# A change to a kernel

A Trainium2 kernel in raw Bass. Each change is traced through the code before it is run; then its result is given, and at the end why.

## The inputs

From the reference program:

~~~python
kernel_name = 'mk_gnn_preln_d2_gnn_r64_dba9a5'
~~~

The reference program's inputs, by name, type and shape:

~~~text
x: float32 [100000, 16]
src: int32 [50000]
dst: int32 [50000]
edge_attr_16: float32 [50000, 16]
edge_attr_8: float32 [50000, 8]
L0_gnn_W1: float32 [8, 64]
L0_gnn_b1: float32 [64]
L0_gnn_W2: float32 [64, 256]
L0_gnn_b2: float32 [256]
L0_gnn_root: float32 [16, 16]
L0_gnn_bias: float32 [16]
L0_gnn_ln_w: float32 [16]
L0_gnn_ln_b: float32 [16]
L1_gnn_W_msg: float32 [16, 256]
L1_gnn_b_msg: float32 [256]
L1_gnn_W_attn: float32 [16, 256]
L1_gnn_b_attn: float32 [256]
~~~

## The kernel

This version passes the check below. Parts that the changes do not touch are left out, as marked.

~~~python
from contextlib import ExitStack
import concourse.bass as bass
from concourse import mybir
F32 = mybir.dt.float32
I32 = mybir.dt.int32
BF16 = mybir.dt.bfloat16
ALU = mybir.AluOpType
ACT = mybir.ActivationFunctionType
X = mybir.AxisListType.X
N = 100000
E = 50000
C = 16
P = 125
T = E // P
CT = 8
CE = CT * P
NCH = T // CT
NP = N // P
NS = NP // NCH
W = C * C
HID = 64
K8 = 8
ENDS = 2 * T
EP = 100
EG = ENDS // EP
SPLITC = E // 8 // (NCH // 2)
NB = 10
NN = NP // NB
EPS = 1e-5
SKIP = float(1 << 20)
BIG = 3.0e38
LINKS1 = 52
STEPS = NCH * 4
class Chain:
    def __init__(self, sem):
        self.sem, self.count, self.loop = sem, 0, None
    def next(self):
        self.count += 1
        if self.loop is None:
            return self.count
        i, first, per = self.loop
        return i * per + (self.count - first * per)
    def enter(self, i, first, per):
        self.loop = (i, first, per)
        self.start = self.count
    def leave(self, times):
        per = self.loop[2]
        assert self.count - self.start == per, (self.count, self.start, per)
        self.count = self.start + times * per
        self.loop = None
def gnn_kernel(nc, x, src_cols, dst, dst_cols, ends, end_cols, ea16T, ea8T, W1, b1, W2, b2, root, bias, ln_w, ln_b,
               Wm, bm, Wa, ba, ident, fold, out, part=2):
    agg_tab = nc.dram_tensor("agg_tab", [N, C + 1], F32, kind="Internal").ap()
    ft_tab = nc.dram_tensor("ft_tab", [N, C], F32, kind="Internal").ap()
    x1_tab = nc.dram_tensor("x1_tab", [N, C], F32, kind="Internal").ap()
    stack_tab = nc.dram_tensor("stack_tab", [6 * C, E], BF16, kind="Internal").ap()
    flag_tab = nc.dram_tensor("flag_tab", [E], F32, kind="Internal").ap()
    with ExitStack() as ctx:
        def sb(name, shape, dt=F32):
            return ctx.enter_context(nc.sbuf_tensor(name, shape, dt))
        def sem(name):
            return ctx.enter_context(nc.semaphore(name))
        def sem2(name):
            return [sem(f"{name}_even"), sem(f"{name}_odd")]
        hb = sb("hb", [P, NP * C])
        ident_sb = sb("ident_sb", [128, 128])
# ... lines 67 to 82 left out
        live_e = sb("live_e", [128, ENDS])
        idx_e = sb("idx_e", [EP, EG], I32)
        bound0 = sb("bound0", [C + 1, ENDS])
        bound1 = sb("bound1", [128, 3, 2, ENDS])
        ARENA = 26000
        arena = sb("arena", [128, ARENA])
        place = [0]
        def carve(rows, cols, dt=F32):
            words = cols if dt != BF16 else cols // 2
            a = arena[0:rows, place[0]:place[0] + words]
            place[0] += words
            assert place[0] <= ARENA, place[0]
            return a if dt == F32 else a.bitcast(dt)
# ... lines 96 to 117 left out
        place[0] = 0
# ... lines 119 to 132 left out
        place[0] = base
# ... lines 134 to 140 left out
        place[0] = 0
        src1 = [carve(P, CT, I32) for _ in range(2)]
        rows1 = [carve(P, CT * C).rearrange("p (t c) -> p t c", c=C) for _ in range(2)]
        h1 = [carve(P, CT * C).rearrange("p (t c) -> p t c", c=C) for _ in range(2)]
        sq1 = carve(P, CT * C).rearrange("p (t c) -> p t c", c=C)
# ... lines 146 to 148 left out
        dsb = [carve(P, CE, I32) for _ in range(2)]
        dc1 = [carve(P, 2 * CT).rearrange("p (k t) -> p k t", k=2) for _ in range(2)]
        sc1 = [carve(P, CT, I32) for _ in range(2)]
        base1 = place[0]
        Sm = [carve(P, CT * P).rearrange("p (t e) -> p t e", t=CT) for _ in range(2)]
        Lm = [carve(P, CT * P).rearrange("p (t e) -> p t e", t=CT) for _ in range(2)]
        En = [carve(P, 4 * W).rearrange("p (t m w) -> p t m w", t=2, m=2) for _ in range(4)]
        Mx = [carve(128, 4 * P).rearrange("p (h e) -> p h e", h=2) for _ in range(2)]
        MT = [carve(P, 2 * W).rearrange("p (t w) -> p t w", t=2) for _ in range(2)]
        dd = [carve(P, 2 * W).rearrange("p (t w) -> p t w", t=2) for _ in range(2)]
        ex = [carve(P, 2 * W).rearrange("p (t w) -> p t w", t=2) for _ in range(2)]
        lnd = carve(P, 2 * W).rearrange("p (t w) -> p t w", t=2)
        Rd = [carve(P, 2 * W).rearrange("p (t w) -> p t w", t=2) for _ in range(2)]
        at = carve(P, 2 * W).rearrange("p (t w) -> p t w", t=2)
        wv = [carve(P, 2 * W).rearrange("p (t w) -> p t w", t=2) for _ in range(2)]
        vr = [carve(P, 2 * C).rearrange("p (t c) -> p t c", t=2) for _ in range(2)]
        fts = [carve(P, CT * C).rearrange("p (t c) -> p t c", t=CT) for _ in range(2)]
        top1, place[0] = place[0] - 2 * CT * C, base1
        bm_m, bm_x, bm_c, bm_w, bm_a, bm_r = (carve(128, 2 * ENDS).rearrange("p (h e) -> p h e", h=2) for _ in range(6))
        bm_nf, bm_sf = (carve(128, ENDS) for _ in range(2))
        end_ft = carve(EP, EG * C).rearrange("p (g c) -> p g c", g=EG)
        fin = [carve(P, NN * C) for _ in range(3)]
        assert place[0] <= top1
        bank = [ctx.enter_context(nc.psum_tensor(f"bank{i}", [128, 512], F32)) for i in range(8)]
        s_const = sem("s_const")
        s_dload = sem("s_dload")
# ... lines 175 to 216 left out
        l1_in = sem2("l1_in")
        l1_got = sem2("l1_got")
        l1_gate = sem("l1_gate")
        l1_ones = sem("l1_ones")
        l1_pre = sem("l1_pre")
        l1_A = sem("l1_A")
        l1_e = sem("l1_e")
        l1_T = sem("l1_T")
        l1_M = sem("l1_M")
        l1_MT = sem("l1_MT")
        l1_MTc = sem("l1_MTc")
        l1_B = sem("l1_B")
        l1_d = sem("l1_d")
        l1_ex = sem("l1_ex")
        l1_D = sem("l1_D")
        l1_ln = sem("l1_ln")
        l1_R = sem("l1_R")
        l1_w = sem("l1_w")
        l1_F = sem("l1_F")
        l1_Fc = sem("l1_Fc")
        l1_put = sem2("l1_put")
        b_d = sem("b_d")
        b_x = sem("b_x")
# ... lines 240 to 245 left out
        f_out = [sem(f"f_out{k}") for k in range(3)]
        def wait_pos(eng, s, value):
            if not (isinstance(value, int) and value <= 0):
                eng.wait_ge(s, value)
        def valid(i, k):
            return not isinstance(i, int) or 0 <= 8 * i + k < STEPS
        def run_slots(eng, slot):
            for k in range(8):
                slot(0, k)
            with eng.Fori(1, STEPS // 8) as i:
                for k in range(8):
                    slot(i, k)
            for k in range(4):
                slot(STEPS // 8, k)
        block = ctx.enter_context(nc.Block())
        def bcast_rows(ap, rows, cols):
            return ap.rearrange("(a n) -> a n", a=1).broadcast_to([rows, cols])
        x_part = x.rearrange("(p n) c -> p (n c)", p=P)
        @block.sync
        def _(sp):
# ... lines 266 to 288 left out
            def load(i, b):
                c = 2 * i + b
                if not (isinstance(i, int) and i == 0):
                    sp.wait_ge(l0_msg, c - 1)
                    sp.wait_ge(l0_seg, c - 1)
                sp.dma_start(src0[b], src_cols[:, bass.ds(c * CT, CT)]).then_inc(l0_in[b], 16)
                sp.dma_start(ea8[b], ea8T[:, bass.ds(c * CE, CE)]).then_inc(l0_in[b], 16)
                sp.dma_start(dstb[b], bcast_rows(dst[bass.ds(c * CE, CE)], P, CE)).then_inc(l0_in[b], 16)
                sp.dma_start(xin[b][:, CT:, :].rearrange("p t c -> p (t c)"),
                             x_part[:, bass.ds(c * NS * C, NS * C)]).then_inc(l0_in[b], 16)
                if b == 1:
                    if not (isinstance(i, int) and i == 0):
# ... lines 301 to 305 left out
            with sp.Fori(1, NCH // 2) as i:
                load(i, 0)
                load(i, 1)
            sp.wait_ge(l0_put[0], 128 * (NCH // 2))
            sp.wait_ge(l0_put[1], 128 * (NCH // 2))
            sp.wait_ge(l0_end, 16 * EG)
            sp.wait_ge(l0_rootc, NCH)
            sp.wait_ge(sp_out, 96 * (NCH // 2))
            for k in range(NB):
                if k >= 2:
# ... lines 316 to 322 left out
                return
            sp.wait_ge(n_x1, NB)
            sp.wait_ge(n_out, 16 * NB)
            def load1(i, b):
                c = 2 * i + b
                if not (isinstance(i, int) and i == 0):
                    sp.wait_ge(l1_F, 4 * (c - 1))
                sp.dma_start(src1[b], src_cols[:, bass.ds(c * CT, CT)]).then_inc(l1_in[b], 16)
                sp.dma_start(stk[b][0:6 * C, :], stack_tab[:, bass.ds(c * CE, CE)]).then_inc(l1_in[b], 16)
                sp.dma_start(flg[b], bcast_rows(flag_tab[bass.ds(c * CE, CE)], 128, CE)).then_inc(l1_in[b], 16)
                sp.dma_start(dsb[b], bcast_rows(dst[bass.ds(c * CE, CE)], P, CE)).then_inc(l1_in[b], 16)
            load1(0, 0)
            load1(0, 1)
            with sp.Fori(1, NCH // 2) as i:
                load1(i, 0)
                load1(i, 1)
            sp.wait_ge(l1_put[0], 128 * (NCH // 2))
            sp.wait_ge(l1_put[1], 128 * (NCH // 2))
            sp.wait_ge(b_put, 16 * EG)
            for k in range(NB + 2):
                if k < NB:
# ... lines 344 to 358 left out
            def gather(i, b):
                pool.wait_ge(l0_in[b], 64 * (i + 1))
                pool.sem_inc(l0_gate, 1)
                for t in range(CT):
                    pool.indirect_dma_start(out=xin[b][:, t, :], out_offset=None, in_=x,
                                            in_offset=bass.IndirectOffsetOnAxis(ap=src0[b][:, t:t + 1], axis=0)
                                            ).then_inc(l0_got[b], 16)
            def scatter(i, b):
                pool.wait_ge(l0_segc, 2 * i + b + 1)
                pool.sem_inc(l0_gate, 1)
                for t in range(CT):
                    pool.indirect_dma_start(out=agg_tab, out_offset=bass.IndirectOffsetOnAxis(ap=sc0[b][:, t:t + 1], axis=0),
                                            in_=segs[b][:, t, :], in_offset=None,
                                            bounds_check=N - 1, oob_is_err=False).then_inc(l0_put[b], 16)
# ... lines 373 to 395 left out
            def gather1(i, b):
                c = 2 * i + b
                pool.wait_ge(l1_in[b], 64 * (i + 1))
                if not (isinstance(i, int) and i == 0):
                    pool.wait_ge(l1_pre, c - 1)
                pool.sem_inc(l1_gate, 1)
                for t in range(CT):
                    pool.indirect_dma_start(out=rows1[b][:, t, :], out_offset=None, in_=x1_tab,
                                            in_offset=bass.IndirectOffsetOnAxis(ap=src1[b][:, t:t + 1], axis=0)
                                            ).then_inc(l1_got[b], 16)
            def scatter1(i, b):
                pool.wait_ge(l1_Fc, 2 * i + b + 1)
                pool.sem_inc(l1_gate, 1)
                for t in range(CT):
                    pool.indirect_dma_start(out=ft_tab, out_offset=bass.IndirectOffsetOnAxis(ap=sc1[b][:, t:t + 1], axis=0),
                                            in_=fts[b][:, t, :], in_offset=None,
                                            bounds_check=N - 1, oob_is_err=False).then_inc(l1_put[b], 16)
# ... lines 413 to 427 left out
        def _(pe):
            pe.wait_ge(s_const, 16 * 28)
            pe.wait_ge(s_ones, 1)
            def weights(i, b, s):
                c = 2 * i + b
                if not (isinstance(i, int) and i == 0 and b == 0 and s < 2):
                    pe.wait_ge(l0_prod, 4 * c + s - 1)
                for k in range(2):
                    t = 2 * s + k
                    ins = pe.matmul(bank[s % 2][0:P, k * W:(k + 1) * W], hid[b][:, t * P:(t + 1) * P], w2_sb[:, :],
                                    start=True, stop=True)
                ins.then_inc(l0_w, 1)
# ... lines 440 to 493 left out
            def edge_weights(i, k):
                b, s = (k % 8) // 4, k % 4
                n = 8 * i + k
                if s == 0:
                    if isinstance(i, int):
                        pe.wait_ge(l1_in[b], 64 * (n // 8 + 1))
                    else:
                        pe.wait_ge(l1_in[b], 64 * (i + k // 8 + 1))
                for t in range(2):
                    wait_pos(pe, l1_e, 2 * n + t - 1)
                    pe.matmul(bank[t][0:P, :], stk[b][:, (2 * s + t) * P:(2 * s + t + 1) * P], wstack[:, :],
                              start=True, stop=True).then_inc(l1_A, 1)
            def slot(i, k):
                if valid(i, k):
                    edge_weights(i, k)
                k -= 1
                if valid(i, k):
                    n = 8 * i + k
                    pe.wait_ge(l1_e, 2 * n + 2)
                    wait_pos(pe, l1_M, n)
                    for t in range(2):
                        for h in range(2):
                            ins = pe.transpose(bank[2][:, (2 * h + t) * P:(2 * h + t + 1) * P],
                                               En[k % 4][:, t, 1, h * 128:(h + 1) * 128], ident_sb[0:P, 0:P])
                    ins.then_inc(l1_T, 1)
                if valid(i, k - 1):
                    n, q, b, s = 8 * i + k - 1, (k - 1) % 2, ((k - 1) % 8) // 4, (k - 1) % 4
                    pe.wait_ge(l1_M, n + 1)
                    wait_pos(pe, l1_MTc, n)
                    for t in range(2):
                        for h in range(2):
                            ins = pe.transpose(bank[3][0:P, (2 * t + h) * 128:(2 * t + h + 1) * 128],
                                               Mx[q][:, h, t * P:(t + 1) * P], ident_sb[:, :])
                    ins.then_inc(l1_MT, 1)
                    pe.wait_ge(l1_MTc, n + 1)
                    wait_pos(pe, l1_d, n)
                    if s == 0:
                        wait_pos(pe, l1_Fc, (n // 4 if isinstance(n, int) else 2 * i + (k - 1) // 4) - 1)
                    for t in range(2):
                        tt = 2 * s + t
                        pe.matmul(bank[4][0:P, t * W:(t + 1) * W], Lm[b][:, tt, :], MT[q][:, t, :], start=True, stop=True)
                        for h in range(2):
                            ins = pe.matmul(bank[7][:, b * 96 + h * 16 + 2 * tt:b * 96 + h * 16 + 2 * tt + 2],
                                            MT[q][:, t, h * 128:(h + 1) * 128], Lm[b][:, tt, 0:P:P - 1],
                                            start=True, stop=True)
                    ins.then_inc(l1_B, 1)
                if valid(i, k - 2):
                    n, q, b, s = 8 * i + k - 2, k % 2, ((k - 2) % 8) // 4, (k - 2) % 4
                    pe.wait_ge(l1_ex, n + 1)
                    wait_pos(pe, l1_ln, n)
                    for t in range(2):
                        tt = 2 * s + t
                        pe.matmul(bank[5][0:P, t * W:(t + 1) * W], Sm[b][:, tt, :], ex[q][:, t, :], start=True, stop=True)
                        for h in range(2):
                            ins = pe.matmul(bank[7][:, b * 96 + 32 + h * 16 + 2 * tt:b * 96 + 32 + h * 16 + 2 * tt + 2],
                                            ex[q][:, t, h * 128:(h + 1) * 128], Sm[b][:, tt, 0:P:P - 1],
                                            start=True, stop=True)
                    ins.then_inc(l1_D, 1)
                if valid(i, k - 3):
                    n, q, b, s = 8 * i + k - 3, (k - 3) % 2, ((k - 3) % 8) // 4, (k - 3) % 4
                    pe.wait_ge(l1_w, n + 1)
                    for t in range(2):
                        tt = 2 * s + t
                        pe.matmul(bank[6][0:P, b * 128 + tt * C:b * 128 + (tt + 1) * C], Sm[b][:, tt, :], vr[q][:, t, :],
                                  start=True, stop=True)
                        for h in range(2):
                            ins = pe.matmul(bank[7][:, b * 96 + 64 + h * 16 + 2 * tt:b * 96 + 64 + h * 16 + 2 * tt + 2],
                                            wv[q][:, t, h * 128:(h + 1) * 128], Sm[b][:, tt, 0:P:P - 1],
                                            start=True, stop=True)
                    ins.then_inc(l1_F, 1)
            run_slots(pe, slot)
            pe.wait_ge(b_q, 1)
            for g in range(EG):
                for h in range(2):
                    ins = pe.matmul(bank[0][0:EP, g * C:(g + 1) * C], bm_a[:, h, g * EP:(g + 1) * EP], fold_sb[:, :],
# ... lines 569 to 571 left out
        def _(act):
# ... lines 573 to 589 left out
            def chunk(i, b):
# ... lines 591 to 602 left out
                nc.scalar.activation(hT, bank[4][:, 0:256].rearrange("p (g e) -> p g e", g=2)[:, :, 0:P],
                                     ACT.Copy).then_inc(l0_htc, 1)
                act.wait_ge(l0_root, c + 1)
                nc.scalar.activation(rr[:, bass.ds(c * NS * C, NS * C)], bank[5][0:P, 0:NS * C],
                                     ACT.Copy).then_inc(l0_rootc, 1)
                act.wait_ge(l0_seg, c + 1)
                if not (isinstance(i, int) and i == 0):
                    act.wait_ge(l0_put[b], 128 * i)
                nc.scalar.activation(bound0[:, bass.ds(c * 2 * CT, 2 * CT)], bank[7][0:C + 1, 0:2 * CT], ACT.Copy)
                nc.scalar.activation(segs[b].rearrange("p t c -> p (t c)"), bank[6][0:P, 0:CT * (C + 1)],
                                     ACT.Copy).then_inc(l0_segc, 1)
                if b == 1:
                    act.wait_ge(sp_done, i + 1)
                    for j, k in enumerate((0, 0, 1, 1, 0, 2)):
                        act.dma_start(stack_tab[j * C:(j + 1) * C, :].rearrange("c (b n) -> (c b) n", b=8)
                                      [:, bass.ds(i * SPLITC, SPLITC)], spb[:, k, :]).then_inc(sp_out, 16)
            chunk(0, 0)
            chunk(0, 1)
# ... lines 621 to 624 left out
            nc.scalar.activation(end_seg.rearrange("p g c -> p (g c)"), bank[6][0:EP, 0:EG * (C + 1)],
                                 ACT.Copy).then_inc(l0_runc, 1)
            for k in range(NB):
                act.wait_ge(n_sq, k + 1)
# ... lines 629 to 641 left out
                act.wait_ge(n_out, 16 * (NB + 1))
            if part == 1:
                return
            def slot(i, k):
                if valid(i, k - 1):
                    n, q = 8 * i + k - 1, (k - 1) % 2
                    act.wait_ge(l1_MT, n + 1)
                    wait_pos(act, l1_B, n - 1)
                    nc.scalar.activation(MT[q], bank[3][0:P, :].rearrange("p (t w) -> p t w", t=2),
                                         ACT.Copy).then_inc(l1_MTc, 1)
                if valid(i, k - 2):
                    n, q = 8 * i + k - 2, k % 2
                    act.wait_ge(l1_d, n + 1)
                    wait_pos(act, l1_w, n - 1)
                    nc.scalar.activation(ex[q], dd[q], ACT.Exp).then_inc(l1_ex, 1)
                    act.wait_ge(l1_D, n + 1)
                    nc.scalar.activation(lnd, bank[5][0:P, :].rearrange("p (t w) -> p t w", t=2),
                                         ACT.Ln).then_inc(l1_ln, 1)
                    act.wait_ge(l1_ln, n + 1)
                    nc.scalar.activation(Rd[q], lnd, ACT.Exp, scale=-1.0).then_inc(l1_R, 1)
                if valid(i, k - 3) and (k - 3) % 4 == 3:
                    b = ((k - 3) % 8) // 4
                    c = 2 * i + (k - 3) // 4
                    act.wait_ge(l1_F, 4 * c + 4)
                    wait_pos(act, l1_put[b], 128 * (i + (k - 3) // 8))
                    nc.scalar.activation(bound1[:, :, :, bass.ds(c * 2 * CT, 2 * CT)],
                                         bank[7][:, b * 96:(b + 1) * 96].rearrange("p (m h e) -> p m h e", m=3, h=2),
                                         ACT.Copy)
                    nc.scalar.activation(fts[b].rearrange("p t c -> p (t c)"), bank[6][0:P, b * 128:(b + 1) * 128],
                                         ACT.Copy).then_inc(l1_Fc, 1)
            run_slots(act, slot)
            act.wait_ge(b_d, 1)
            nc.scalar.activation(bm_c[:, :, :], bm_c[:, :, :], ACT.Exp).then_inc(b_x, 1)
            nc.scalar.activation(bm_w[:, :, :], bm_w[:, :, :], ACT.Exp).then_inc(b_x, 1)
            act.wait_ge(b_f, 1)
            nc.scalar.activation(end_ft.rearrange("p g c -> p (g c)"), bank[0][0:EP, 0:EG * C],
                                 ACT.Copy).then_inc(b_fc, 1)
        @block.vector
        def _(dve):
            ch = Chain(s_dve)
            V = nc.vector
            def link(ins):
                ins.then_inc(s_dve, 1)
                dve.wait_ge(s_dve, ch.next())
            def rstd(y, v, t, total):
                link(V.tensor_scalar(v, total, 1.0 / C, EPS, ALU.mult, ALU.add))
                link(V.tensor_scalar(y.bitcast(I32), v.bitcast(I32), -0.5, 1597463007.0, ALU.mult, ALU.add))
                for _ in range(3):
                    link(V.scalar_tensor_tensor(t, y, -0.5, v, ALU.mult, ALU.mult))
                    link(V.tensor_tensor(t, t, y, ALU.mult))
                    link(V.scalar_tensor_tensor(y, t, 1.5, y, ALU.add, ALU.mult))
            def wide(a, rows):
                return a.rearrange("p (n a) -> p n a", a=1).broadcast_to([P, rows, C])
# ... lines 695 to 733 left out
            R = CT + NS
            def layernorm(xi, b_c):
                tot, v, y, t = (st[:, k, :] for k in range(4))
                link(V.tensor_reduce(tot, xi, X, ALU.add))
                link(V.tensor_scalar(tot, tot, -1.0 / C, None, ALU.mult))
                link(V.tensor_tensor(xi, xi, wide(tot, R), ALU.add))
                link(V.tensor_tensor(sq, xi, xi, ALU.mult))
                link(V.tensor_reduce(tot, sq, X, ALU.add))
                rstd(y, v, t, tot)
                link(V.tensor_tensor(sq, xi, wide(y, R), ALU.mult))
# ... lines 744 to 789 left out
            ch.leave(NCH // 2 - 1)
            dve.wait_ge(l0_segc, NCH)
            link(V.tensor_tensor(bound0[:, :], bound0[:, :], live_e[0:C + 1, :], ALU.mult))
            V.tensor_tensor_scan(bound0[:, :], same_e[0:C + 1, :], bound0[:, :], 0.0, ALU.mult, ALU.add
                                 ).then_inc(l0_run, 1)
            for k in range(NB):
# ... lines 796 to 804 left out
                link(V.tensor_scalar(tot, tot, -1.0 / C, None, ALU.mult))
                V.tensor_tensor(nt, nt, wide(tot, NN), ALU.add).then_inc(n_sq, 1)
                dve.wait_ge(n_sqd, k + 1)
                link(V.tensor_reduce(tot, nq, X, ALU.add))
# ... lines 809 to 814 left out
                V.tensor_tensor(z, nt, hb[:, k * NN * C:(k + 1) * NN * C].rearrange("p (n c) -> p n c", c=C),
                                ALU.add).then_inc(n_z, 1)
                dve.wait_ge(n_z, k + 1)
            if part == 1:
# ... lines 819 to 823 left out
            def prelude(i, b):
                c = 2 * i + b
                xi = rows1[b]
                dve.wait_ge(l1_got[b], 128 * (i + 1))
                tot, v, y, t = (st1[:, j, :] for j in range(4))
                link(V.tensor_reduce(tot, xi, X, ALU.add))
                link(V.tensor_scalar(tot, tot, -1.0 / C, None, ALU.mult))
                link(V.tensor_tensor(xi, xi, wide(tot, CT), ALU.add))
                link(V.tensor_tensor(sq1, xi, xi, ALU.mult))
                link(V.tensor_reduce(tot, sq1, X, ALU.add))
                rstd(y, v, t, tot)
                link(V.tensor_tensor(sq1, xi, wide(y, CT), ALU.mult))
                V.tensor_scalar(h1[b], sq1, 0.0, None, ALU.max)
                link(V.tensor_copy(dc1[b], col_f[:, bass.ds(c, 1), :, :].rearrange("p a k t -> p (a k) t")))
                wait_pos(dve, l1_F, 4 * (c - 1))
                wait_pos(dve, l1_put[b], 128 * i)
                V.tensor_copy(sc1[b], col_i[:, bass.ds(c, 1), :].rearrange("p a t -> p (a t)"))
                for t in range(CT):
                    d = dsb[b][:, t * P:(t + 1) * P]
                    V.tensor_scalar(Sm[b][:, t, :], d, dc1[b][:, 0, t:t + 1], None, ALU.is_equal)
                    ins = V.tensor_scalar(Lm[b][:, t, :], d, dc1[b][:, 0, t:t + 1], dc1[b][:, 1, t:t + 1],
                                          ALU.is_equal, ALU.mult)
                ins.then_inc(l1_pre, 1)
                dve.wait_ge(l1_pre, c + 1)
            def slot(i, k):
                if valid(i, k) and k % 4 == 0:
                    if isinstance(i, int):
                        prelude((2 * i + k // 4) // 2, k // 4)
                    else:
                        prelude(i, k // 4)
                if valid(i, k):
                    n, b, s = 8 * i + k, k // 4, k % 4
                    for t in range(2):
                        dve.wait_ge(l1_A, 2 * n + t + 1)
                        V.tensor_tensor(En[k % 4][:, t, :, :].rearrange("p m (i o) -> p m i o", o=C),
                                        bank[t][0:P, :].rearrange("p (m i o) -> p m i o", m=2, o=C),
                                        h1[b][:, 2 * s + t, :].rearrange("p (m i o) -> p m i o", m=1, o=1)
                                        .broadcast_to([P, 2, C, C]), ALU.mult).then_inc(l1_e, 1)
                if valid(i, k - 1):
                    n, b, s, q = 8 * i + k - 1, ((k - 1) % 8) // 4, (k - 1) % 4, (k - 1) % 2
                    dve.wait_ge(l1_T, n + 1)
                    wait_pos(dve, l1_MT, n - 1)
                    for h in range(2):
                        ins = V.tensor_tensor_scan(Mx[q][:, h, :], flg[b][:, 2 * s * P:(2 * s + 2) * P],
                                                   bank[2][:, h * 2 * P:(h + 1) * 2 * P], 0.0, ALU.min, ALU.max)
                    ins.then_inc(l1_M, 1)
                if valid(i, k - 2):
                    n, q = 8 * i + k - 2, k % 2
                    dve.wait_ge(l1_B, n + 1)
                    wait_pos(dve, l1_ex, n - 1)
                    V.tensor_tensor(dd[q], En[(k - 2) % 4][:, :, 1, :],
                                    bank[4][0:P, :].rearrange("p (t w) -> p t w", t=2), ALU.subtract).then_inc(l1_d, 1)
                if valid(i, k - 3):
                    n, q = 8 * i + k - 3, (k - 3) % 2
                    dve.wait_ge(l1_R, n + 1)
                    wait_pos(dve, l1_F, n - 1)
                    link(V.tensor_tensor(at, ex[q], Rd[q], ALU.mult))
                    link(V.tensor_tensor(wv[q], at, En[(k - 3) % 4][:, :, 0, :], ALU.mult))
                    V.tensor_reduce(vr[q], wv[q].rearrange("p t (i o) -> p t o i", i=C), X, ALU.add).then_inc(l1_w, 1)
            for k in range(8):
                slot(0, k)
            with dve.Fori(1, STEPS // 8) as i:
                ch.enter(i, 1, LINKS1)
                for k in range(8):
                    slot(i, k)
            ch.leave(STEPS // 8 - 1)
            for k in range(4):
                slot(STEPS // 8, k)
            dve.wait_ge(l1_Fc, NCH)
            V.tensor_scalar(bm_nf, live_e[:, :], 2.0, -1.0, ALU.mult, ALU.add)
            link(V.tensor_scalar(bm_sf, same_e[:, :], 2.0, -1.0, ALU.mult, ALU.add))
# ... lines 895 to 914 left out
            for k in range(NB):
                dve.wait_ge(f_in[k % 3], 16 * (k // 3 + 1))
                V.tensor_tensor(fin[k % 3], fin[k % 3], hb[:, k * NN * C:(k + 1) * NN * C], ALU.add).then_inc(f_sum, 1)
_OUTS = [((N, C), 'float32')]
PART = 2
def kernel(**inputs):
# ... lines 921 to 928 left out
    sent = {
# ... lines 930 to 937 left out
        "fold": _np.tile(_np.eye(C, dtype=_np.float32), (8, 1)),
    }
    arrays, args = {}, []
    for name, value in sent.items():
        value = _np.ascontiguousarray(value)
        arrays[f"in_{name}_dram"] = value
        args.append(nc.dram_tensor(f"in_{name}_dram", value.shape, _mybir.dt.from_np(value.dtype),
                                   kind="ExternalInput").ap())
    for i, (shape, dtype) in enumerate(_OUTS):
        args.append(nc.dram_tensor(f"out_{i}_dram", shape, _mybir.dt.from_np(_np.dtype(dtype)),
# ... lines 948 to 952 left out
~~~

## The check

Each version is built for the chip and then run in the instruction-level simulator with its race detector on. The run must end, and the outputs must be finite and agree with the reference within bounds. A version can fail by a data race, a semaphore race, a deadlock, NaN or inf, wrong values, a read of memory that it has not written, or a refusal by the build. The simulator fills memory that was never written with NaN and refuses most reads of bytes that still belong to an earlier tile.

## Change 1, to the kernel above

~~~diff
--- before.py
+++ after.py
@@ -55,6 +55,7 @@
     x1_tab = nc.dram_tensor("x1_tab", [N, C], F32, kind="Internal").ap()
     stack_tab = nc.dram_tensor("stack_tab", [6 * C, E], BF16, kind="Internal").ap()
     flag_tab = nc.dram_tensor("flag_tab", [E], F32, kind="Internal").ap()
+    row_tab = nc.dram_tensor("row_tab", [4, T, 2, W], F32, kind="Internal").ap()
     with ExitStack() as ctx:
         def sb(name, shape, dt=F32):
             return ctx.enter_context(nc.sbuf_tensor(name, shape, dt))
@@ -83,8 +84,7 @@
         live_e = sb("live_e", [128, ENDS])
         idx_e = sb("idx_e", [EP, EG], I32)
         bound0 = sb("bound0", [C + 1, ENDS])
-        bound1 = sb("bound1", [128, 3, 2, ENDS])
-        ARENA = 26000
+        ARENA = 27400
         arena = sb("arena", [128, ARENA])
         place = [0]
         def carve(rows, cols, dt=F32):
@@ -152,23 +152,30 @@
         base1 = place[0]
         Sm = [carve(P, CT * P).rearrange("p (t e) -> p t e", t=CT) for _ in range(2)]
         Lm = [carve(P, CT * P).rearrange("p (t e) -> p t e", t=CT) for _ in range(2)]
-        En = [carve(P, 4 * W).rearrange("p (t m w) -> p t m w", t=2, m=2) for _ in range(4)]
+        En = [carve(P, 4 * W).rearrange("p (t m w) -> p t m w", t=2, m=2) for _ in range(8)]
         Mx = [carve(128, 4 * P).rearrange("p (h e) -> p h e", h=2) for _ in range(2)]
         MT = [carve(P, 2 * W).rearrange("p (t w) -> p t w", t=2) for _ in range(2)]
         dd = [carve(P, 2 * W).rearrange("p (t w) -> p t w", t=2) for _ in range(2)]
         ex = [carve(P, 2 * W).rearrange("p (t w) -> p t w", t=2) for _ in range(2)]
-        lnd = carve(P, 2 * W).rearrange("p (t w) -> p t w", t=2)
+        lnd = [carve(P, 2 * W).rearrange("p (t w) -> p t w", t=2) for _ in range(2)]
         Rd = [carve(P, 2 * W).rearrange("p (t w) -> p t w", t=2) for _ in range(2)]
         at = carve(P, 2 * W).rearrange("p (t w) -> p t w", t=2)
         wv = [carve(P, 2 * W).rearrange("p (t w) -> p t w", t=2) for _ in range(2)]
+        arow = [carve(2, 2 * W) for _ in range(2)]
         vr = [carve(P, 2 * C).rearrange("p (t c) -> p t c", t=2) for _ in range(2)]
         fts = [carve(P, CT * C).rearrange("p (t c) -> p t c", t=CT) for _ in range(2)]
         top1, place[0] = place[0] - 2 * CT * C, base1
-        bm_m, bm_x, bm_c, bm_w, bm_a, bm_r = (carve(128, 2 * ENDS).rearrange("p (h e) -> p h e", h=2) for _ in range(6))
+        rows4 = [carve(EP, EG * W).rearrange("p (g w) -> p g w", g=EG) for _ in range(4)]
+        bound1 = carve(128, 6 * ENDS).rearrange("p (m h e) -> p m h e", m=3, h=2)
+        bm_r = carve(128, 2 * ENDS).rearrange("p (h e) -> p h e", h=2)
         bm_nf, bm_sf = (carve(128, ENDS) for _ in range(2))
         end_ft = carve(EP, EG * C).rearrange("p (g c) -> p g c", g=EG)
+        assert place[0] <= top1
+        place[0] = base1
+        bm_m, bm_x, bm_c, bm_w, bm_a = (carve(128, 2 * ENDS).rearrange("p (h e) -> p h e", h=2) for _ in range(5))
+        assert place[0] <= base1 + 4 * EG * W
+        place[0] = base1
         fin = [carve(P, NN * C) for _ in range(3)]
-        assert place[0] <= top1
         bank = [ctx.enter_context(nc.psum_tensor(f"bank{i}", [128, 512], F32)) for i in range(8)]
         s_const = sem("s_const")
         s_dload = sem("s_dload")
@@ -217,6 +224,7 @@
         l1_in = sem2("l1_in")
         l1_got = sem2("l1_got")
         l1_gate = sem("l1_gate")
+        l1_sp = sem("l1_sp")
         l1_ones = sem("l1_ones")
         l1_pre = sem("l1_pre")
         l1_A = sem("l1_A")
@@ -233,6 +241,16 @@
         l1_R = sem("l1_R")
         l1_w = sem("l1_w")
         l1_F = sem("l1_F")
+        l1_S = sem("l1_S")
+        l1_L = sem("l1_L")
+        l1_ac = sem("l1_ac")
+        l1_rowd = sem2("l1_rowd")
+        l1_rowl = sem2("l1_rowl")
+        l1_rowa = sem2("l1_rowa")
+        b_in = sem("b_in")
+        b_row = sem("b_row")
+        b_T = sem("b_T")
+        b_Tc = sem("b_Tc")
         l1_Fc = sem("l1_Fc")
         l1_put = sem2("l1_put")
         b_d = sem("b_d")
@@ -249,14 +267,23 @@
                 eng.wait_ge(s, value)
         def valid(i, k):
             return not isinstance(i, int) or 0 <= 8 * i + k < STEPS
-        def run_slots(eng, slot):
+        def run_slots(eng, slot, chain=None, links=0):
+            turns = STEPS // 8
             for k in range(8):
                 slot(0, k)
-            with eng.Fori(1, STEPS // 8) as i:
+            with eng.Fori(1, turns - 1) as i:
+                if chain:
+                    chain.enter(i, 1, links)
                 for k in range(8):
                     slot(i, k)
-            for k in range(4):
-                slot(STEPS // 8, k)
+            if chain:
+                chain.leave(turns - 2)
+            for k in range(8):
+                slot(turns - 1, k)
+            for k in range(5):
+                slot(turns, k)
+        def both(a):
+            return a.rearrange("p (t w) -> p t w", t=2)
         block = ctx.enter_context(nc.Block())
         def bcast_rows(ap, rows, cols):
             return ap.rearrange("(a n) -> a n", a=1).broadcast_to([rows, cols])
@@ -323,19 +350,47 @@
                 return
             sp.wait_ge(n_x1, NB)
             sp.wait_ge(n_out, 16 * NB)
-            def load1(i, b):
-                c = 2 * i + b
-                if not (isinstance(i, int) and i == 0):
-                    sp.wait_ge(l1_F, 4 * (c - 1))
+            def load1(i, k):
+                c, b = 2 * i + k // 4, (k % 8) // 4
+                wait_pos(sp, l1_A, 8 * (c - 1))
+                sp.sem_inc(l1_sp, 1)
+                wait_pos(sp, l1_M, 4 * (c - 1))
+                sp.sem_inc(l1_sp, 1)
                 sp.dma_start(src1[b], src_cols[:, bass.ds(c * CT, CT)]).then_inc(l1_in[b], 16)
                 sp.dma_start(stk[b][0:6 * C, :], stack_tab[:, bass.ds(c * CE, CE)]).then_inc(l1_in[b], 16)
                 sp.dma_start(flg[b], bcast_rows(flag_tab[bass.ds(c * CE, CE)], 128, CE)).then_inc(l1_in[b], 16)
                 sp.dma_start(dsb[b], bcast_rows(dst[bass.ds(c * CE, CE)], P, CE)).then_inc(l1_in[b], 16)
+            def rows_of(m, i, k):
+                return row_tab[m, bass.ds(16 * i + 2 * k, 2), :, :].rearrange("t q w -> q t w")
+            def slot(i, k):
+                if k % 4 == 1 and valid(i, k + 3):
+                    load1(i, k + 3)
+                if valid(i, k - 3):
+                    n, q = 8 * i + k - 3, (k - 3) % 2
+                    sp.wait_ge(l1_d, n + 1)
+                    sp.sem_inc(l1_sp, 1)
+                    sp.dma_start(rows_of(0, i, k - 3), En[(k - 3) % 8][0:P:P - 1, :, 1, :]).then_inc(l1_rowd[q], 16)
+                    sp.dma_start(rows_of(1, i, k - 3), dd[q][0:P:P - 1, :, :]).then_inc(l1_rowd[q], 16)
+                if valid(i, k - 4):
+                    n, q = 8 * i + k - 4, k % 2
+                    sp.wait_ge(l1_ln, n + 1)
+                    sp.sem_inc(l1_sp, 1)
+                    sp.dma_start(rows_of(2, i, k - 4), lnd[q][0:P:P - 1, :, :]).then_inc(l1_rowl[q], 16)
+                if valid(i, k - 5):
+                    n, q = 8 * i + k - 5, (k - 5) % 2
+                    sp.wait_ge(l1_ac, n + 1)
+                    sp.sem_inc(l1_sp, 1)
+                    sp.dma_start(rows_of(3, i, k - 5), both(arow[q])).then_inc(l1_rowa[q], 16)
             load1(0, 0)
-            load1(0, 1)
-            with sp.Fori(1, NCH // 2) as i:
-                load1(i, 0)
-                load1(i, 1)
+            run_slots(sp, slot)
+            for q in range(2):
+                sp.wait_ge(l1_rowd[q], 16 * STEPS)
+                sp.wait_ge(l1_rowl[q], 8 * STEPS)
+                sp.wait_ge(l1_rowa[q], 8 * STEPS)
+            sp.wait_ge(l1_F, STEPS)
+            for m in range(4):
+                sp.dma_start(rows4[m], row_tab[m, :, :, :].rearrange("t q w -> (t q) w")
+                             .rearrange("(g p) w -> p g w", p=EP)).then_inc(b_in, 16)
             sp.wait_ge(l1_put[0], 128 * (NCH // 2))
             sp.wait_ge(l1_put[1], 128 * (NCH // 2))
             sp.wait_ge(b_put, 16 * EG)
@@ -506,18 +561,25 @@
             def slot(i, k):
                 if valid(i, k):
                     edge_weights(i, k)
-                k -= 1
-                if valid(i, k):
-                    n = 8 * i + k
+                if valid(i, k - 4):
+                    n, q, b, s = 8 * i + k - 4, k % 2, ((k - 4) % 8) // 4, k % 4
+                    pe.wait_ge(l1_ex, n + 1)
+                    wait_pos(pe, l1_ln, n)
+                    for t in range(2):
+                        ins = pe.matmul(bank[5][0:P, t * W:(t + 1) * W], Sm[b][:, 2 * s + t, :], ex[q][:, t, :],
+                                        start=True, stop=True)
+                    ins.then_inc(l1_D, 1)
+                if valid(i, k - 1):
+                    n = 8 * i + k - 1
                     pe.wait_ge(l1_e, 2 * n + 2)
                     wait_pos(pe, l1_M, n)
                     for t in range(2):
                         for h in range(2):
                             ins = pe.transpose(bank[2][:, (2 * h + t) * P:(2 * h + t + 1) * P],
-                                               En[k % 4][:, t, 1, h * 128:(h + 1) * 128], ident_sb[0:P, 0:P])
+                                               En[(k - 1) % 8][:, t, 1, h * 128:(h + 1) * 128], ident_sb[0:P, 0:P])
                     ins.then_inc(l1_T, 1)
-                if valid(i, k - 1):
-                    n, q, b, s = 8 * i + k - 1, (k - 1) % 2, ((k - 1) % 8) // 4, (k - 1) % 4
+                if valid(i, k - 2):
+                    n, q = 8 * i + k - 2, k % 2
                     pe.wait_ge(l1_M, n + 1)
                     wait_pos(pe, l1_MTc, n)
                     for t in range(2):
@@ -525,43 +587,40 @@
                             ins = pe.transpose(bank[3][0:P, (2 * t + h) * 128:(2 * t + h + 1) * 128],
                                                Mx[q][:, h, t * P:(t + 1) * P], ident_sb[:, :])
                     ins.then_inc(l1_MT, 1)
-                    pe.wait_ge(l1_MTc, n + 1)
-                    wait_pos(pe, l1_d, n)
+                if valid(i, k - 5):
+                    n, q, b, s = 8 * i + k - 5, (k - 5) % 2, ((k - 5) % 8) // 4, (k - 5) % 4
+                    pe.wait_ge(l1_w, n + 1)
+                    wait_pos(pe, l1_ac, n)
                     if s == 0:
-                        wait_pos(pe, l1_Fc, (n // 4 if isinstance(n, int) else 2 * i + (k - 1) // 4) - 1)
-                    for t in range(2):
-                        tt = 2 * s + t
-                        pe.matmul(bank[4][0:P, t * W:(t + 1) * W], Lm[b][:, tt, :], MT[q][:, t, :], start=True, stop=True)
-                        for h in range(2):
-                            ins = pe.matmul(bank[7][:, b * 96 + h * 16 + 2 * tt:b * 96 + h * 16 + 2 * tt + 2],
-                                            MT[q][:, t, h * 128:(h + 1) * 128], Lm[b][:, tt, 0:P:P - 1],
-                                            start=True, stop=True)
-                    ins.then_inc(l1_B, 1)
-                if valid(i, k - 2):
-                    n, q, b, s = 8 * i + k - 2, k % 2, ((k - 2) % 8) // 4, (k - 2) % 4
-                    pe.wait_ge(l1_ex, n + 1)
-                    wait_pos(pe, l1_ln, n)
-                    for t in range(2):
-                        tt = 2 * s + t
-                        pe.matmul(bank[5][0:P, t * W:(t + 1) * W], Sm[b][:, tt, :], ex[q][:, t, :], start=True, stop=True)
-                        for h in range(2):
-                            ins = pe.matmul(bank[7][:, b * 96 + 32 + h * 16 + 2 * tt:b * 96 + 32 + h * 16 + 2 * tt + 2],
-                                            ex[q][:, t, h * 128:(h + 1) * 128], Sm[b][:, tt, 0:P:P - 1],
-                                            start=True, stop=True)
-                    ins.then_inc(l1_D, 1)
-                if valid(i, k - 3):
-                    n, q, b, s = 8 * i + k - 3, (k - 3) % 2, ((k - 3) % 8) // 4, (k - 3) % 4
-                    pe.wait_ge(l1_w, n + 1)
+                        wait_pos(pe, l1_Fc, 2 * i + (k - 5) // 4)
                     for t in range(2):
                         tt = 2 * s + t
                         pe.matmul(bank[6][0:P, b * 128 + tt * C:b * 128 + (tt + 1) * C], Sm[b][:, tt, :], vr[q][:, t, :],
                                   start=True, stop=True)
-                        for h in range(2):
-                            ins = pe.matmul(bank[7][:, b * 96 + 64 + h * 16 + 2 * tt:b * 96 + 64 + h * 16 + 2 * tt + 2],
-                                            wv[q][:, t, h * 128:(h + 1) * 128], Sm[b][:, tt, 0:P:P - 1],
-                                            start=True, stop=True)
+                        ins = pe.matmul(bank[7][0:2, t * W:(t + 1) * W], Sm[b][:, tt, 0:P:P - 1], wv[q][:, t, :],
+                                        start=True, stop=True)
                     ins.then_inc(l1_F, 1)
+                if valid(i, k - 2):
+                    n, q, b, s = 8 * i + k - 2, k % 2, ((k - 2) % 8) // 4, (k - 2) % 4
+                    pe.wait_ge(l1_MTc, n + 1)
+                    wait_pos(pe, l1_d, n)
+                    if s == 0:
+                        pe.wait_ge(l1_L, 2 * i + (k - 2) // 4 + 1)
+                    for t in range(2):
+                        ins = pe.matmul(bank[4][0:P, t * W:(t + 1) * W], Lm[b][:, 2 * s + t, :], MT[q][:, t, :],
+                                        start=True, stop=True)
+                    ins.then_inc(l1_B, 1)
             run_slots(pe, slot)
+            pe.wait_ge(b_row, 2)
+            pe.wait_ge(l1_Fc, NCH)
+            for j in range(12):
+                m, h, r = j // 4, j // 2 % 2, j % 2
+                if j >= 8:
+                    pe.wait_ge(b_Tc, j - 7)
+                for g in range(4):
+                    ins = pe.transpose(bank[j % 8][:, g * EP:(g + 1) * EP],
+                                       rows4[(0, 2, 3)[m]][:, 4 * r + g, h * 128:(h + 1) * 128], ident_sb[0:EP, 0:EP])
+                ins.then_inc(b_T, 1)
             pe.wait_ge(b_q, 1)
             for g in range(EG):
                 for h in range(2):
@@ -642,34 +701,54 @@
                 act.wait_ge(n_out, 16 * (NB + 1))
             if part == 1:
                 return
+            act.preload_act_table_set("natural_log_exp_and_others")
             def slot(i, k):
-                if valid(i, k - 1):
-                    n, q = 8 * i + k - 1, (k - 1) % 2
+                if k == 0:
+                    act.preload_act_table_set("natural_log_exp_and_others")
+                if valid(i, k - 4):
+                    n, q = 8 * i + k - 4, k % 2
+                    act.wait_ge(l1_D, n + 1)
+                    wait_pos(act, l1_rowl[q], 8 * (n - k % 2))
+                    wait_pos(act, l1_w, n - 1)
+                    nc.scalar.activation(lnd[q], both(bank[5][0:P, :]), ACT.Ln).then_inc(l1_ln, 1)
+                    act.wait_ge(l1_ln, n + 1)
+                    nc.scalar.activation(Rd[q], lnd[q], ACT.Exp, scale=-1.0).then_inc(l1_R, 1)
+                if valid(i, k - 2):
+                    n, q = 8 * i + k - 2, k % 2
                     act.wait_ge(l1_MT, n + 1)
                     wait_pos(act, l1_B, n - 1)
-                    nc.scalar.activation(MT[q], bank[3][0:P, :].rearrange("p (t w) -> p t w", t=2),
-                                         ACT.Copy).then_inc(l1_MTc, 1)
+                    nc.scalar.activation(MT[q], both(bank[3][0:P, :]), ACT.Copy).then_inc(l1_MTc, 1)
+                if k % 4 == 1 and valid(i, k - 1):
+                    b, c = (k % 8) // 4, 2 * i + k // 4
+                    act.wait_ge(l1_S, c + 1)
+                    wait_pos(act, l1_B, 4 * (c - 1))
+                    for t in range(CT):
+                        ins = nc.scalar.activation(Lm[b][:, t, :], Sm[b][:, t, :], ACT.Copy,
+                                                   scale=dc1[b][:, 1, t:t + 1])
+                    ins.then_inc(l1_L, 1)
+                if valid(i, k - 5):
+                    n, q = 8 * i + k - 5, (k - 5) % 2
+                    act.wait_ge(l1_F, n + 1)
+                    wait_pos(act, l1_rowa[q], 8 * (n - (k - 5) % 2))
+                    nc.scalar.activation(arow[q], bank[7][0:2, :], ACT.Copy).then_inc(l1_ac, 1)
+                    if (k - 5) % 4 == 3:
+                        b, c = ((k - 5) % 8) // 4, 2 * i + (k - 5) // 4
+                        wait_pos(act, l1_put[b], 128 * (i + (k - 5) // 8))
+                        nc.scalar.activation(fts[b].rearrange("p t c -> p (t c)"), bank[6][0:P, b * 128:(b + 1) * 128],
+                                             ACT.Copy).then_inc(l1_Fc, 1)
                 if valid(i, k - 2):
                     n, q = 8 * i + k - 2, k % 2
                     act.wait_ge(l1_d, n + 1)
                     wait_pos(act, l1_w, n - 1)
                     nc.scalar.activation(ex[q], dd[q], ACT.Exp).then_inc(l1_ex, 1)
-                    act.wait_ge(l1_D, n + 1)
-                    nc.scalar.activation(lnd, bank[5][0:P, :].rearrange("p (t w) -> p t w", t=2),
-                                         ACT.Ln).then_inc(l1_ln, 1)
-                    act.wait_ge(l1_ln, n + 1)
-                    nc.scalar.activation(Rd[q], lnd, ACT.Exp, scale=-1.0).then_inc(l1_R, 1)
-                if valid(i, k - 3) and (k - 3) % 4 == 3:
-                    b = ((k - 3) % 8) // 4
-                    c = 2 * i + (k - 3) // 4
-                    act.wait_ge(l1_F, 4 * c + 4)
-                    wait_pos(act, l1_put[b], 128 * (i + (k - 3) // 8))
-                    nc.scalar.activation(bound1[:, :, :, bass.ds(c * 2 * CT, 2 * CT)],
-                                         bank[7][:, b * 96:(b + 1) * 96].rearrange("p (m h e) -> p m h e", m=3, h=2),
-                                         ACT.Copy)
-                    nc.scalar.activation(fts[b].rearrange("p t c -> p (t c)"), bank[6][0:P, b * 128:(b + 1) * 128],
-                                         ACT.Copy).then_inc(l1_Fc, 1)
             run_slots(act, slot)
+            act.wait_ge(b_in, 64)
+            nc.scalar.activation(rows4[2], rows4[2], ACT.Exp).then_inc(b_row, 1)
+            for j in range(12):
+                m, h, r = j // 4, j // 2 % 2, j % 2
+                act.wait_ge(b_T, j + 1)
+                nc.scalar.activation(bound1[:, m, h, r * 4 * EP:(r + 1) * 4 * EP], bank[j % 8][:, 0:4 * EP],
+                                     ACT.Copy).then_inc(b_Tc, 1)
             act.wait_ge(b_d, 1)
             nc.scalar.activation(bm_c[:, :, :], bm_c[:, :, :], ACT.Exp).then_inc(b_x, 1)
             nc.scalar.activation(bm_w[:, :, :], bm_w[:, :, :], ACT.Exp).then_inc(b_x, 1)
@@ -833,32 +912,31 @@
                 link(V.tensor_reduce(tot, sq1, X, ALU.add))
                 rstd(y, v, t, tot)
                 link(V.tensor_tensor(sq1, xi, wide(y, CT), ALU.mult))
-                V.tensor_scalar(h1[b], sq1, 0.0, None, ALU.max)
+                wait_pos(dve, l1_L, c - 1)
+                V.tensor_scalar(h1[b], sq1, 0.0, None, ALU.max).then_inc(l1_pre, 1)
                 link(V.tensor_copy(dc1[b], col_f[:, bass.ds(c, 1), :, :].rearrange("p a k t -> p (a k) t")))
+            def same_segment(i, b):
+                c = 2 * i + b
                 wait_pos(dve, l1_F, 4 * (c - 1))
                 wait_pos(dve, l1_put[b], 128 * i)
                 V.tensor_copy(sc1[b], col_i[:, bass.ds(c, 1), :].rearrange("p a t -> p (a t)"))
-                for t in range(CT):
-                    d = dsb[b][:, t * P:(t + 1) * P]
-                    V.tensor_scalar(Sm[b][:, t, :], d, dc1[b][:, 0, t:t + 1], None, ALU.is_equal)
-                    ins = V.tensor_scalar(Lm[b][:, t, :], d, dc1[b][:, 0, t:t + 1], dc1[b][:, 1, t:t + 1],
-                                          ALU.is_equal, ALU.mult)
-                ins.then_inc(l1_pre, 1)
-                dve.wait_ge(l1_pre, c + 1)
+                V.tensor_tensor(Sm[b], dsb[b].rearrange("p (t e) -> p t e", e=P),
+                                dc1[b][:, 0, :].rearrange("p (t a) -> p t a", a=1).broadcast_to([P, CT, P]),
+                                ALU.is_equal).then_inc(l1_S, 1)
             def slot(i, k):
                 if valid(i, k) and k % 4 == 0:
-                    if isinstance(i, int):
-                        prelude((2 * i + k // 4) // 2, k // 4)
-                    else:
-                        prelude(i, k // 4)
+                    prelude(i, k // 4)
                 if valid(i, k):
                     n, b, s = 8 * i + k, k // 4, k % 4
+                    wait_pos(dve, l1_rowd[k % 2], 16 * (n - 6 - k % 2))
                     for t in range(2):
                         dve.wait_ge(l1_A, 2 * n + t + 1)
-                        V.tensor_tensor(En[k % 4][:, t, :, :].rearrange("p m (i o) -> p m i o", o=C),
+                        V.tensor_tensor(En[k % 8][:, t, :, :].rearrange("p m (i o) -> p m i o", o=C),
                                         bank[t][0:P, :].rearrange("p (m i o) -> p m i o", m=2, o=C),
                                         h1[b][:, 2 * s + t, :].rearrange("p (m i o) -> p m i o", m=1, o=1)
                                         .broadcast_to([P, 2, C, C]), ALU.mult).then_inc(l1_e, 1)
+                if valid(i, k) and k % 4 == 1:
+                    same_segment(i, k // 4)
                 if valid(i, k - 1):
                     n, b, s, q = 8 * i + k - 1, ((k - 1) % 8) // 4, (k - 1) % 4, (k - 1) % 2
                     dve.wait_ge(l1_T, n + 1)
@@ -867,28 +945,24 @@
                         ins = V.tensor_tensor_scan(Mx[q][:, h, :], flg[b][:, 2 * s * P:(2 * s + 2) * P],
                                                    bank[2][:, h * 2 * P:(h + 1) * 2 * P], 0.0, ALU.min, ALU.max)
                     ins.then_inc(l1_M, 1)
+                if valid(i, k - 4):
+                    n, q = 8 * i + k - 4, k % 2
+                    dve.wait_ge(l1_R, n + 1)
+                    wait_pos(dve, l1_F, n - 1)
+                    link(V.tensor_tensor(at, ex[q], Rd[q], ALU.mult))
+                    link(V.tensor_tensor(wv[q], at, En[(k - 4) % 8][:, :, 0, :], ALU.mult))
+                    V.tensor_reduce(vr[q], wv[q].rearrange("p t (i o) -> p t o i", i=C), X, ALU.add).then_inc(l1_w, 1)
                 if valid(i, k - 2):
                     n, q = 8 * i + k - 2, k % 2
                     dve.wait_ge(l1_B, n + 1)
                     wait_pos(dve, l1_ex, n - 1)
-                    V.tensor_tensor(dd[q], En[(k - 2) % 4][:, :, 1, :],
-                                    bank[4][0:P, :].rearrange("p (t w) -> p t w", t=2), ALU.subtract).then_inc(l1_d, 1)
-                if valid(i, k - 3):
-                    n, q = 8 * i + k - 3, (k - 3) % 2
-                    dve.wait_ge(l1_R, n + 1)
-                    wait_pos(dve, l1_F, n - 1)
-                    link(V.tensor_tensor(at, ex[q], Rd[q], ALU.mult))
-                    link(V.tensor_tensor(wv[q], at, En[(k - 3) % 4][:, :, 0, :], ALU.mult))
-                    V.tensor_reduce(vr[q], wv[q].rearrange("p t (i o) -> p t o i", i=C), X, ALU.add).then_inc(l1_w, 1)
-            for k in range(8):
-                slot(0, k)
-            with dve.Fori(1, STEPS // 8) as i:
-                ch.enter(i, 1, LINKS1)
-                for k in range(8):
-                    slot(i, k)
-            ch.leave(STEPS // 8 - 1)
-            for k in range(4):
-                slot(STEPS // 8, k)
+                    wait_pos(dve, l1_rowd[q], 16 * (n - k % 2))
+                    V.tensor_tensor(dd[q], En[(k - 2) % 8][:, :, 1, :], both(bank[4][0:P, :]),
+                                    ALU.subtract).then_inc(l1_d, 1)
+            run_slots(dve, slot, ch, LINKS1)
+            dve.wait_ge(b_in, 64)
+            V.tensor_tensor(rows4[0], rows4[0], rows4[1], ALU.subtract).then_inc(b_row, 1)
+            dve.wait_ge(b_Tc, 12)
             dve.wait_ge(l1_Fc, NCH)
             V.tensor_scalar(bm_nf, live_e[:, :], 2.0, -1.0, ALU.mult, ALU.add)
             link(V.tensor_scalar(bm_sf, same_e[:, :], 2.0, -1.0, ALU.mult, ALU.add))
~~~

### Trace

1. Hunks in order. DRAM `row_tab` [4,T,2,W] is added. `bound1` leaves its own tensor and ARENA goes from 26000 to 27400. `En` goes to 8 slots, `lnd` to 2, `arow` is new; `rows4`, `bound1`, `bm_*` and `fin` overlay from `base1`. New semaphores are `l1_sp`, `l1_S`, `l1_L`, `l1_ac`, `l1_rowd/l/a`, `b_in`, `b_row`, `b_T`, `b_Tc`. `run_slots` peels the last turn and runs five tail slots. SP gains row stores and a final load. PE reorders, with bank 7 now [0:2]. ACT builds `Lm` and copies `arow`. DVE splits off `same_segment`.

2. Constants: T=400, NCH=50, STEPS=200, STEPS//8=25, ENDS=800, EG=8, W=256. `Fori(1, 24)` covers 1..23, then turn 24 has n=192..199, and turn 25 has k=0..4 for n up to 199 through k-5=-1. `ch.leave(turns - 2)` is 23 turns. The chain's links per turn are two preludes plus eight slots. Prelude: 5 + rstd 2+9=11 + 1 + 1 = 18; two give 36. Eight slots of 2 links give 16. Total 52 = LINKS1. In the tail, turn 24 uses integers and plain counts. With turn 0 having fewer links, `i * per + (count - first * per)` is linear in i from the count at i=1. Closed.

3. SBUF space. Removed: `bound1`, 4800 words. Added to the arena: 1400. The total falls by 3400 words. Arena content from `base1`: Sm 2000, Lm 2000, En 8192, Mx 1000, MT 1024, dd 1024, ex 1024, lnd 1024, Rd 1024, at 512, wv 1024, arow 1024, vr 64, fts 256, which is 21192. Before the base: src1 16, rows1 256, h1 256, sq1 128, omitted st1/stk/flg, dsb 2000, dc1 32, sc1 16. The omitted stk is 2×500 words, flg is 2×1000 in F32 or 1000 in BF16, and st1 about 32. The base is about 5736 or 4736; with the larger value the total is 26928, under 27400. The old total with the same base is 5736+21192-4096-512-1024=21296, well under 26000, so another overlay sets 26000 or it had slack.

4. Do the overlays fit? `top1` is base1+20936. `rows4` is 4×2048=8192, `bound1` 4800, `bm_r` 1600, two of 800, `end_ft` 128: 16320, fits. `bm_*` five × 1600 = 8000 ≤ 8192. `fin` 3×NN*C = 3×80×16=3840, fits within the bm area. Overlays of `rows4` over live buffers: `rows4` spans offsets 0 to 8192, over Sm, Lm and En[0..4]. The final SP loads wait for `l1_F` = 200, and for all row stores. F(199) needs w(199), the last En reader on DVE, and itself is the last Sm reader. Lm readers are B matmuls, earlier on PE than F(199). ACT reads of Sm for Lm come before B. Closed by `sp.wait_ge(l1_F, STEPS)`.

5. `bound1` spans offsets 8192..12992, over En[4..7] (offsets 8096..12192) and Mx. ACT writes it after `b_T`, and PE's transposes wait for `b_row` 2, which follows `b_in` 64. Ordered after everything. `bm_m` and the others overlay `rows4`; DVE writes them after `b_Tc` 12, when the transposes have read `rows4`. `bm_r`, `bm_nf`, `bm_sf` lie at 12992..16192, over Mx, MT, dd, ex: all read. `fin` loads overlay `bm_m`, `bm_x`, `bm_c`. Previously `fin` carved separately; now its load must follow bm reads. In SP the loads follow `sp.wait_ge(b_put, 16 * EG)`, which is downstream of PE's fold matmul of `bm_a`, itself a chain product. Closed.

6. Row loads: `row_tab[m]` "t q w -> (t q) w" gives row 2t+q, 800 rows; g,p with p=100. `rows_of` writes "t q w -> q t w" with source `En[0:P:P-1, :, 1, :]`: partitions 0 and 124, then t, w. Matches. End columns are e=2t+q; in the old layout bound1 column c*16+2tt+{0,1}. The same. `bound1[:, m, h, r*400:...]` from g=4r..4r+3. Matches.

7. Max at the ends: the old first family was MT (running max) through Lm columns. Now rows4[0]=En-dd, and dd=En-B, so this is B = Lm·MT, the segment's max within block. Old: MT[:, :]^T with Lm[:, 0] gives sum over e of MT[e,w]*Lm[e,0], the same as row 0 of B. En-(En-B) is rounding-level. When En is much greater in size than B the error is still tiny. ex sum: old raw, now exp(lnd). a: `arow` = Sm columns 0,124 against wv, [2,512]. Each matches.

8. PE matmul operand `Sm[b][:, tt, 0:P:P - 1]` as stationary gives two output partitions, bank 7 [0:2], 256 columns each, 512 in all. Legal. ACT reads `bank[7][0:2, :]` after `l1_F`, and PE waits `l1_ac, n` before step n. Bank 6 is written by F(n) while ACT reads `fts` half for chunk c after `l1_ac`. F of the next chunk's s=0 waits `wait_pos(pe, l1_Fc, 2i+(k-5)//4)`: for n=4, value 1, chunk 0 copied. No bank 6 collision.

9. Does that form a deadlock? ACT at slot k=8: order D(n=4) part, MT(6), L, F(3) with Fc, then ex(6). PE slot 8: edge(8), D(4), T(7), MT(6), F(3), B(6). PE slot 9 F(4) needs Fc 1, done in ACT slot 8. DVE slot 8: e(8), M(7), w(4), d(6). PE F(3) needs w(3), from DVE slot 7. DVE w(4) needs R(4), ACT slot 8 first, needing D(4), needing ex(4), ACT slot 6. DVE d(6) needs B(6), PE slot 8 last, needing MTc(6), ACT slot 8, needing MT(6), PE, needing M(6), DVE slot 7. ACT's `l1_ln` guard: `wait_pos(act, l1_w, n-1)`: n=4 wants w 3, steps 0..2. Fine.

10. Lm: ACT at k%4==1, slot 1: waits `l1_S` 1. DVE slot 1 issues `same_segment` after e(1). B(0) at PE slot 2 waits `l1_L` 1. ACT slot 1 has no earlier blocked work. At slot 5: waits `l1_B, 4(c-1)`=0, S 2; DVE slot 5 same_segment for c=1: F ≥0. At slot 9, c=2: DVE waits `l1_F, 4*(c-1)`=4, F(3), PE slot 8, needing w(3) and ac 3. F(3) is before B(6) in PE slot 8; fine. ACT L at slot 9 waits B 4, done. But does B of chunk c-2 with Lm[b] finish? 4(c-1)=4 for c=2 is chunk 0. Good. Sm[b] rewritten: readers are D, F, ACT's L. F(3) implies D(3), and L(0) is implied through B. PE's B(6) precedes. Fine.

11. `dc1[b]` is rewritten in prelude c; readers: same_segment (DVE) and ACT's L of chunk c-2. `wait_pos(dve, l1_L, c - 1)` at c=2 wants 1. Closed. `h1[b]` is written after DVE's own e reads; `l1_A` needs `l1_e` for the later ones. The last reader of h1[b] chunk 0 is e(3). PE A(4) waits e counts that pass it. Closed. `h1` is now read at e(n) with no `dve.wait_ge(l1_pre, c+1)`: h1 write increments `l1_pre`, then link(tensor_copy dc1) waits for its own completion. The Vector queue is in order, so completion of the later copy covers h1 completion. Does the simulator's race detector accept that? The kernel's unchanged code relies on the same order: `V.tensor_scalar(bm_nf...)` followed by a linked `bm_sf`, and `nc.scalar.activation(bound0...)` before `segs` with one increment. The Trainium skill (PSUM page) says ScalarE/VectorE queues are strict FIFO. `sc1`, likewise, is unincremented before `l1_S`.

12. The `sc1` reader: Pool's `scatter1` waits `l1_Fc`, downstream of S through L and F. `sc1` overwritten after `l1_put` 128*i. Closed. `gather1` waits `l1_pre, c-1`: rows1[b] of chunk c-2. Now `l1_pre` fires on h1; rows1's last reader is the linked sq1. Closed.

13. SP loads: load1(i,k) at slots 1 and 5 loads chunk k+3=4 → c=1, and 8 → c=2. Waits for c=2: `l1_A, 8`: chunk 0's stk reads; `l1_M, 4`: flg reads of chunk 0. src1[0]: gather of chunk 0 finished? A of 8 needs e(0..), which needs h1 and so got. dsb[0]: last reader is same_segment(0); M(3) comes later on the in-order DVE. Closed. `valid(i, k+3)`: i=24,k=5: 8*24+8=200 invalid. At turn 25, k=1: 204 invalid. `(k % 8)//4` with k=8 gives b=0. In Fori, i=23, k=5 loads c=48. Fine. `l1_A` value at i=0, k=4: 8*(1-1)=0 skipped.

14. c=2's increments on `l1_in[0]` need earlier waiters done: PE waited 64 at n=0 and Pool's gather waited before `l1_A` could reach 8. Closed. `l1_rowd[q]`: n and n+2 stores on the same semaphore. DVE waits `16*(n - k%2)` before d(n): for n=2, 32 = step 0's two stores. Step 2's stores need d(2), after the wait. So increments are ordered and exact. For odd n=3, q=1: 16*(3-1)=32. Good. En wait: `16*(n-6-k%2)`: n=8, 32: step 0's store. At that time rowd[0] may be up to 96: stores for 0,2,4 issued; d(6) waited 96 already. Closed; the value is already surpassed. `l1_rowl`: 8*(n-k%2), n=2 gives 16. `l1_rowa`: same. Final: rowd 16*200=3200, 100 steps×32. Good.

15. dd[q] readers: the ACT ex and SP store; d(n) waits `l1_ex, n-1`. ex[q] written for n waits w n-1, i.e. step n-2: but D(n-2) by w. lnd[q] is overwritten after rowl and same-engine Rd. Rd[q] after w(n-2). En[(k)%8]: slot reused for n=8 at DVE slot 8; reader w(4) done on slot 8; w(0) at slot 4. PE transposes of n=0 long done.

16. En and dd ordering in SP row store: the dd and En store wait `l1_d, n+1`. SP slot order: rowd(k-3), rowl(k-4), rowa(k-5), after load1. Deadlock check: load1 at SP slot 5 waits M 4 (M(3), DVE slot 4), A 8 (PE slot 3). SP slot 7 done before DVE slot 6 d? d(4) at DVE slot 6 needs rowd for n=2: SP slot 5, d(2) at DVE slot 4, behind load1(c=2), whose M(3) is DVE slot 4. Fine. lnd(6) at ACT slot 10 needs rowl(4), SP slot 8, preceded by rowd(5), d(5) DVE slot 7. rowa(3) at ACT slot 10 for n=5: SP slot 8. Fine. Chunk c=2 is loaded in time for slot 8.

17. PE's edge A(n) waits `l1_e, 2n+t-1`, bank t. PE at slot k: edge(k), then D(k-4), which waits ex(k-4), ACT slot k-2 last. `wait_pos(pe, l1_ln, n)` is step n-1, ACT slot k-1. Fine. Bank 4: PE B(n) waits d n. Bank 3: MT(n) waits MTc n. Bank 2: waits M n. MT[q] overwritten waits B n-1. Mx waits MT n-1.

18. The final phase: transposes into banks 0..7 wait `b_row` 2 and `l1_Fc` 50. Bank j%8 for j≥8 waits `b_Tc, j-7`. j=8 wants 1, copy 0. Bank 0 then is used by fold matmul after `b_q`, later than `b_Tc` 12 through DVE. Bank 7's final arow read precedes `b_in`. Transposed inputs are 100 partitions, `ident_sb[0:EP,0:EP]`. `rows4[2]` exp runs on ACT, `rows4[0]` on DVE.

19. `preload_act_table_set` is a builder call in ACT, in the loop at k==0. The Trainium skill says the `natural_log_exp_and_others` set holds exp and ln. Whether this method accepts the call cannot be read here. The Fori placement is plain. Exp of `rows4[2]` with lnd finite is finite. `is_equal` with I32 `dsb` and F32 `dc1` as two tensors: values to 100000 are exact in the fp32 compute. `Lm` by ACT Copy with a pointer scale of 0/1-like data equals the old product.

20. `sp.sem_inc(l1_sp, 1)` between waits has no waiter and is harmless; DRAM `row_tab` loads wait for all stores. Weighed: the riskiest access is the overlay of `rows4` on Sm, Lm and En, closed by `sp.wait_ge(l1_F, STEPS)` with the row semaphores. No fault was found; the forecast is that the version passes, with residual risk in the table preload call and lines not printed.

Verdict before the run: it passes the check (chance of passing: 80 in 100).

### Result

The version passed the check.

## Why change 1 passed

A near version failed with a data race:

~~~text
PsumBankConflict: PSUM bank conflict (core 0): PE WRITE(bank6) and the earlier Activation READ(bank6) both use PSUM bank 6, partitions 0-31, and nothing orders them: the earlier instruction is Activation instruction #1931 and engine PE is only synchronized with Activation instructions through #1930.
Prior Instruction I-3076 : ACT Activation wait:S[l1_put_even]>=3072 out=[dt.float32@arena_set+26672:[[27400, 125], [1, 128]]] in=[dt.float32@bank6_set:[[512, 125], [1, 128]], 0, 1, 0] func=ActivationFunctionType.Copy  update:S[l1_Fc]++1
[cut]
~~~

From that version to this one:

~~~diff
--- before.py
+++ after.py
@@ -593,5 +593,5 @@
                     wait_pos(pe, l1_ac, n)
                     if s == 0:
-                        wait_pos(pe, l1_Fc, 2 * i + (k - 5) // 4 - 1)
+                        wait_pos(pe, l1_Fc, 2 * i + (k - 5) // 4)
                     for t in range(2):
                         tt = 2 * s + t
~~~

The weak place is PSUM bank 6. PE writes one chunk's half, `b * 128 + tt * C`, while ACT copies the other half into `fts`. The halves are disjoint columns, but they share a bank and quadrants. The skill's PSUM page says that two engines there at once collide whatever the columns.

At `s == 0`, `wait_pos(pe, l1_Fc, 2 * i + (k - 5) // 4)` asks for c copies, so chunk c-1 has been read out. The near line had `- 1`, which frees only the same half (chunk c-2).

Its message names the copy with wait 3072 = 128·24, which is chunk 48. The PE write is likely step 196, chunk 49. The near wait asks for 48, the passing one for 49. `wait_pos(pe, l1_ac, n)` reaches only the preceding `arow` copy, likely #1930, while the `fts` copy is #1931.

The old kernel's `l1_Fc` wait also reached only c-2. There D of the following step waited for `l1_ex` before F, and that `Exp` came after the `fts` copy on ACT. In the new order, PE slot 201, with step 196, waits for ex(197) from ACT slot 199, but the copy is in slot 200, so the `l1_Fc` wait has to cover it.

The trace in hindsight. The forecast was right. Step 8 decided it: for n=4 the wait value is 1, so chunk 0 is copied before bank 6 is written again.

Step 9, "MT(6), L, F(3)": false, `Lm` is built only at `k % 4 == 1`, so not at slot 8.
Step 10, "PE's B(6) precedes": false of F(3), which PE issues before B(6) in slot 8; B(0), in PE slot 2, is the one that carries L(0) ahead of F(3).
Step 14, "d(6) waited 96 already": false, e(8) precedes d(6) in slot 8; d(4) had waited 64, which still covers 32.
Step 15, "reader w(4)": false, step 8 reuses En[0], last read by DVE in w(0); w(4) reads En[4].

Step 3 guessed the left-out base; the message's 26672 = 5736+20936 bears out its larger value. Step 19's doubt about `preload_act_table_set` is settled for build and simulator; a chip was not run.

To carry over. When a software pipeline is reordered, recheck each PSUM bank whose halves share quadrants and alternate between a writer and a reader on two engines: the writer's waits, the one for the half itself or another before the write, must cover the other half's last read too, since a wait on an earlier instruction of the reading engine stops short of it.
